# A change to a kernel

A Trainium2 kernel in Tile for eight cores. Each change is traced through the code before it is run; then its result is given, and at the end why.

## The inputs

From the reference program:

~~~python
kernel_name = 'mk_seq_preln_d1_jaxref_r2_58f5d5'
~~~

The reference program's inputs, by name, type and shape, before any split over the cores:

~~~text
L0_attn_hidden_states: bfloat16 [4, 1024, 1024]
L0_attn_Wq: bfloat16 [1024, 1024]
L0_attn_bq: bfloat16 [1024]
L0_attn_Wk: bfloat16 [1024, 1024]
L0_attn_bk: bfloat16 [1024]
L0_attn_Wv: bfloat16 [1024, 1024]
L0_attn_bv: bfloat16 [1024]
L0_ffn_weight: bfloat16 [1024, 1024]
L0_ffn_scale_weight: bfloat16 [1024]
L0_ffn_bias: bfloat16 [1024]
~~~

## The kernel

This version passes the check below.

~~~python
import concourse.bass as bass
from concourse import mybir
from concourse.masks import make_identity
from concourse.libnrt import (
    PhysicalAddress,
    get_dma_mask_from_physical,
    logical_to_physical_core_id,
)
F32 = mybir.dt.float32
BF = mybir.dt.bfloat16
ALU = mybir.AluOpType
ACT = mybir.ActivationFunctionType
AX = mybir.AxisListType
GROUP = [list(range(8))]
HEADS = ("core_b", "hbm")
def input_shard_spec():
    return {
        "L0_attn_hidden_states": ("core_a", HEADS, None),
        "L0_attn_Wq": (None, HEADS),
        "L0_attn_Wk": (None, HEADS),
        "L0_attn_Wv": (None, HEADS),
        "L0_attn_bq": (HEADS,),
        "L0_attn_bk": (HEADS,),
        "L0_ffn_weight": (HEADS, None),
        "L0_ffn_scale_weight": (HEADS,),
    }
def kernel(tc, ins, outs):
    nc = tc.nc
    x = ins["L0_attn_hidden_states"]
    out = outs[0]
    P = 128
    with (
        tc.sbuf_pool(name="const", bufs=1) as cp,
        tc.sbuf_pool(name="work", bufs=1) as wp,
        tc.sbuf_pool(name="stream", bufs=3) as sp,
        tc.psum_pool(name="psum", bufs=2) as pp,
        tc.tile_pool(name="dram", bufs=1, space=bass.MemoryType.DRAM) as dp,
    ):
        def ps(tag, shape, dt, bufs):
            return pp.tile(shape, dt, name=tag, tag=tag, bufs=bufs)
        ident = cp.tile([P, P], BF, name="ident")
        make_identity(nc, ident[:])
        strip = cp.tile([P, 64], BF, name="strip")
        nc.vector.memset(strip[:], 0.0)
        for s in range(2):
            nc.vector.memset(strip[64 * s : 64 * s + 64, 31 + s : 32 + s], 1.0)
        pfx = cp.tile([32, 32], BF, name="pfx")
        forced = cp.tile([32, 256], F32, name="forced")
        iota1 = cp.tile([P, 64], BF, name="iota1")
        mhalf = cp.tile([P, 8], F32, name="mhalf")
        nc.vector.memset(mhalf[:], -0.5)
        warm = cp.tile([P, 8], F32, name="warm")
        nc.scalar.activation(warm[:], mhalf[:], ACT.Exp)
        W = {}
        for k in "qkv":
            W[k] = cp.tile([P, 8, 256], BF, name="w" + k)
        def load_w(k, eng=nc.sync):
            eng.dma_start(out=W[k][:], in_=ins["L0_attn_W" + k].rearrange("(a p) c -> p a c", p=P))
        xo = [[cp.tile([P, 1024], BF, name=f"xo{p}{t}") for t in range(2)] for p in range(2)]
        for p in range(2):
            for t in range(2):
                nc.sync.dma_start(out=xo[p][t][:], in_=x[p, t * P : (t + 1) * P, :])
        load_w("q")
        brow = cp.tile([P, 2, 2], BF, name="brow")
        with nc.allow_non_contiguous_dma(reason="small bias columns"):
            nc.sync.dma_start(out=brow[:, 0, :], in_=ins["L0_attn_bq"].rearrange("(m p) -> p m", p=P))
            nc.sync.dma_start(out=brow[:, 1, :], in_=ins["L0_attn_bk"].rearrange("(m p) -> p m", p=P))
        bcol = cp.tile([P, 2, 2], F32, name="bcol")
        bvb = cp.tile([P, 1024], BF, name="bvb")
        fbb = cp.tile([P, 1024], BF, name="fbb")
        scl_b = cp.tile([P, 2], BF, name="scl_b")
        scl = cp.tile([P, 2], F32, name="scl")
        with nc.allow_non_contiguous_dma(reason="scale columns"):
            nc.sync.dma_start(out=scl_b[:], in_=ins["L0_ffn_scale_weight"].rearrange("(a p) -> p a", p=P))
        wn = sp.tile([P, 2, 1024], BF, name="wn", tag="t4", bufs=3)
        nc.sync.dma_start(out=wn[:], in_=ins["L0_ffn_weight"].rearrange("(t p) c -> p t c", p=P))
        def ln_stats(src):
            st = sp.tile([P, 2, 6], F32, name="st")
            for c in range(2):
                nc.vector.bn_stats(st[:, c, :], src[:, c * 512 : (c + 1) * 512])
            mv = sp.tile([P, 2], F32, name="mv")
            nc.vector.bn_aggr(mv[:], st[:])
            rs2 = sp.tile([P, 1], F32, name="rs2")
            nc.vector.tensor_scalar(mv[:, 1:2], mv[:, 1:2], 1e-5, None, op0=ALU.add)
            nc.gpsimd.tensor_tensor(rs2[:], mv[:, 1:2], mhalf[:, 0:1], op=ALU.pow)
            return mv, rs2
        def ln_apply(src, dst, st, eng=nc.vector):
            mv, rs2 = st
            eng.tensor_scalar(dst, src, mv[:, 0:1], rs2[:, 0:1], op0=ALU.subtract, op1=ALU.mult)
        def transpose8(src, dst3, eng):
            tp = ps("tp", [P, 8, P], BF, 2)
            for a in range(8):
                nc.tensor.transpose(tp[:, a, :], src[:, a * P : (a + 1) * P], ident[:])
            if eng == 2:
                nc.scalar.copy(dst3[:, 0:4], tp[:, 0:4])
                nc.vector.tensor_copy(dst3[:, 4:8], tp[:, 4:8])
            elif eng == 0:
                nc.vector.tensor_copy(dst3, tp[:])
            else:
                nc.scalar.copy(dst3, tp[:])
        QK = sp.tile([P, 8, 1024], BF, name="QK", tag="QK", bufs=1)
        KA1 = cp.tile([65, 4, 1024], BF, name="KA1")
        QAs = [[QK[0:65, 2 * m : 2 * m + 2, :] for m in range(2)],
               [W[k][0:65].rearrange("p a c -> p (a c)").rearrange("p (h q) -> p h q", h=2) for k in "qk"]]
        KAs = [QK[0:65, 4:8, :], KA1[:]]
        pts = [[cp.tile([P, 4, 2, P], BF, name=f"pt{t}{i}") for i in range(2)] for t in range(2)]
        VAs = [cp.tile([P, 8, 4, 65], BF, name=f"VA{i}") for i in range(2)]
        gblk = [cp.tile([P, P], BF, name=f"gblk{i}") for i in range(2)]
        def vkeys(j):
            return slice(j * P - 64, j * P + 64)
        def big(name):
            return sp.tile([P, 8, 1024], BF, name=name, tag="big", bufs=3)
        xnT = {}
        QT = [wp.tile([P, 2, 1024], BF, name=f"QT{i}") for i in range(2)]
        KT = [wp.tile([P, 2, 1024], BF, name=f"KT{i}") for i in range(2)]
        ul = {}
        q2s = [None, None]
        nmx = [wp.tile([P, 4, 8], BF, name=f"nmx{i}") for i in range(2)]
        def group(arm):
            root = arm.logical - arm.logical % 4
            return arm.logical % 4, [logical_to_physical_core_id(root + d) for d in range(4)]
        def ports(src, dst):
            return get_dma_mask_from_physical(src, dst)
        def spread(jobs, ns):
            for arm in tc.SwitchCoreId([mybir.EngineType.Pool], n=128):
                r, peers = group(arm)
                me = int(arm) % 128
                pas = [PhysicalAddress.from_phys(q) for q in peers]
                waits = []
                for sem, dst, pieces, acquire in jobs:
                    srcs = [pieces(d) for d in range(4)]
                    if srcs[0] is srcs[1]:
                        mask = ports(me, me)
                        for q in peers:
                            mask &= ports(me, q)
                        ts = [bass.RemoteDMATransfer(
                            dma_engine_mask=mask, src=srcs[0],
                            dsts=[bass.Dst(dst(r), rid=pa.rid, pnc=pa.pnc, write_sem=sem.sem) for pa in pas])]
                        inc = 4 * bin(mask).count("1")
                    else:
                        ts = []
                        inc = 0
                        for d in range(4):
                            ts.append(bass.RemoteDMATransfer(
                                dma_engine_mask=ports(me, peers[d]) & (0x1111 << d), src=srcs[d],
                                dst=bass.Dst(dst(r), rid=pas[d].rid, pnc=pas[d].pnc, write_sem=sem.sem)))
                            inc += bin(ports(peers[d], me) & (0x1111 << r)).count("1")
                    tcc.remote_dma_fused(ts)
                    waits.append((sem, inc, acquire))
                for sem, inc, acquire in waits:
                    tcc.wait_inc(sem, inc, acquire=acquire if isinstance(acquire, list) else [acquire],
                                 expected_ns=ns)
        def keep_warm(src, n):
            acc = ps("sc", [P, 512], F32, 2)
            for _ in range(n):
                nc.tensor.matmul(acc[:], ident[:], src, start=True, stop=True)
        xns = {}
        def own_stats(p, t):
            xns[p, t] = ln_stats(xo[p][t][:])
        def own_apply(p, t):
            xn = sp.tile([P, 1024], BF, name="xn", tag="xn", bufs=2)
            ln_apply(xo[p][t][:], xn[:], xns[p, t])
            xns[p, t] = xn
        def share_x(p):
            jobs = []
            for t in range(2):
                stg = sp.tile([P, 8, P], BF, name="stg", tag="stg", bufs=3)
                transpose8(xns[p, t][:], stg[:], 1 - t)
                jobs.append((xsem[2 * p + t], lambda r, t=t: xnT[p, t][:, r, :, :], lambda d, v=stg[:]: v, xnT[p, t][:]))
            spread(jobs, 7000)
        def scale_w():
            nc.scalar.copy(scl[:], scl_b[:])
            for t in range(2):
                nc.scalar.activation(wn[:, t, :], wn[:, t, :], ACT.Copy, scale=scl[:, t : t + 1])
        def share_w():
            jobs = []
            for t in range(2):
                stg = sp.tile([P, 8, P], BF, name="stg", tag="stg", bufs=3)
                transpose8(wn[:, t, :], stg[:], 1)
                jobs.append((wsem[t], lambda r, t=t: wTd[r // 2][:, 2 * (r % 2) + t, :, :], lambda d, v=stg[:]: v,
                             [wTd[0][:], wTd[1][:]]))
            spread(jobs, 8000)
        def proj(p, k, bi, dst):
            for o in range(4):
                t, m = (o % 2, o // 2) if k == "k" else (o // 2, o % 2)
                if True:
                    acc = ps("mm", [P, 512], F32, 2)
                    accv = acc[:].rearrange("p (r q) -> p r q", q=P)
                    for a in range(8):
                        nc.tensor.matmul(accv, W[k][:, a, m * P : (m + 1) * P], xnT[p, t][:, :, a, :],
                                         start=a == 0, stop=a == 7)
                        if k == "k" and p and a % 2 and a < 7:
                            yield
                    tv = dst[:, m, :].rearrange("p (r u q) -> p u r q", u=2, q=P)[:, t]
                    nc.scalar.activation(tv, accv, ACT.Identity, bias=bcol[:, bi, m : m + 1])
                    if k == "q":
                        qv = q2s[p][:, m, :].rearrange("p (r u q) -> p u r q", u=2, q=P)[:, t]
                        nc.scalar.activation(qv, accv, ACT.Square, bias=bcol[:, bi, m : m + 1])
                    yield
        def alloc_q2(p):
            q2s[p] = sp.tile([P, 2, 1024], BF, name="q2", tag="t4", bufs=3)
        def do_q(p):
            return proj(p, "q", 0, QT[p])
        def qa(p, m):
            for s in range(2):
                nc.sync.dma_start(out=QAs[p][m][0:64, s, :], in_=QT[p][64 * s : 64 * s + 64, m, :])
        def do_k(p):
            return proj(p, "k", 1, KT[p])
        def ka(p, m):
            for s in range(2):
                nc.sync.dma_start(out=KAs[p][0:64, 2 * m + s, :], in_=KT[p][64 * s : 64 * s + 64, m, :])
        def do_v(p):
            for j in range(8):
                acc = ps("mm", [P, 512], F32, 2)
                for a in range(8):
                    for s in range(2):
                        blk = (7 * s if j == 0 else j - 1 + s)
                        lo = 64 * s if j == 0 else 64 - 64 * s
                        nc.tensor.matmul(acc[64 * s : 64 * s + 64, 0:256], xnT[p, blk % 2][:, blk // 2, a, lo : lo + 64],
                                         W["v"][:, a, :], start=a == 0, stop=a == 7)
                nc.scalar.copy(VAs[p][:, j, :, 0:64], acc[:, 0:256].rearrange("p (h d) -> p h d", d=64))
                yield
        def pass1(p, ms=(0, 1)):
            for m in ms:
                for i in range(4):
                    accs = [ps("sc", [P, 512], F32, 2), ps("gs", [P, 512], F32, 2)]
                    for bb in range(2):
                        b = 2 * i + bb
                        for s in range(2):
                            q = QT[p][64 * s : 64 * s + 64, m, b * P : (b + 1) * P]
                            o = accs[s][:, bb * 256 : (bb + 1) * 256]
                            kk = KT[p][64 * s : 64 * s + 64, m, :]
                            if b == 0:
                                nc.tensor.matmul(o[:, 64:256], q, kk[:, 0:192], start=True, stop=True)
                                nc.tensor.matmul(o[:, 0:64], q, kk[:, 0:64], start=True, stop=True)
                            elif b == 7:
                                nc.tensor.matmul(o[:, 0:192], q, kk[:, 832:1024], start=True, stop=True)
                                nc.tensor.matmul(o[:, 192:256], q, kk[:, 960:1024], start=True, stop=True)
                            else:
                                nc.tensor.matmul(o, q, kk[:, b * P - 64 : b * P + 192], start=True, stop=True)
                    for s in range(2):
                        nc.vector.tensor_reduce(nmx[p][:, 2 * m + s, 2 * i : 2 * i + 2],
                                                accs[s][:].rearrange("p (b k) -> p b k", k=256),
                                                axis=AX.X, op=ALU.max, negate=True)
                    yield
                maxrow(p, m)
        def maxrow(p, m):
            tpm = ps("tp", [P, 8, P], BF, 2)
            nc.tensor.transpose(tpm[0:16, 0, :], nmx[p][:, 2 * m : 2 * m + 2, :].rearrange("p h b -> p (h b)"),
                                ident[:])
            nmT = sp.tile([16, P], BF, name="nmT", bufs=4)
            nc.vector.tensor_copy(nmT[:], tpm[0:16, 0, :])
            nmTs[p, m] = nmT
        nmTs = {}
        def put_max(p, m):
            nc.sync.dma_start(out=QAs[p][m][64:65, :, :].rearrange("o h (b q) -> o (h b) q", q=P),
                              in_=nmTs[p, m][:])
        def pass2(p, h, t):
            VA = VAs[p]
            QA, KA = QAs[p][h // 2], KAs[p]
            pt = pts[t][h % 2]
            for i in range(2):
                acc = ps("sc", [P, 512], F32, 2)
                for c in range(4):
                    b = 4 * i + 2 * (c // 2) + t
                    j = b + c % 2
                    o = acc[:, c * P : (c + 1) * P]
                    q = QA[:, h % 2, b * P : (b + 1) * P]
                    ks = min(max(j * P - 64, 0), 896)
                    nc.tensor.matmul(o, KA[:, h, ks : ks + P], q, start=True, stop=True)
                pv2 = pt[:].rearrange("p a k q -> p (a k q)")[:, i * 512 : (i + 1) * 512]
                if i == t:
                    e = slice(0, P) if t == 0 else slice(3 * P, 4 * P)
                    f = slice(P, 4 * P) if t == 0 else slice(0, 3 * P)
                    hp = slice(64 * t, 64 * t + 64)
                    nc.scalar.activation(pv2[hp, e], acc[hp, e], ACT.Exp, scale=0.125)
                    nc.scalar.activation(pv2[:, f], acc[:, f], ACT.Exp, scale=0.125)
                else:
                    nc.scalar.activation(pv2, acc[:], ACT.Exp, scale=0.125)
            yield
            pvb = ps("mm", [P, 512], F32, 2)
            pv = pvb[:, 0:260].rearrange("p (b d) -> p b d", d=65)
            for r in range(4):
                b = 2 * r + t
                for c in range(2):
                    j = (b + c) % 8
                    nc.tensor.matmul(pv[:, r, :], pt[:, r, c, :], VA[:, j, h, :], start=c == 0, stop=c == 1)
            if p not in ul:
                ul[p] = sp.tile([P, 8, 256], BF, name=f"ul{p}", tag="ul", bufs=1)
            rv = sp.tile([P, 4, 1], F32, name="rv")
            nc.vector.reciprocal(rv[:], pv[:, :, 64:65])
            nc.vector.tensor_tensor(rv[:], rv[:], byt(nmk[:, p, :, h], t), op=ALU.mult)
            nc.vector.tensor_tensor(byt(ul[p][:], t)[:, :, h * 64 : h * 64 + 64], pv[:, :, 0:64],
                                    rv[:].to_broadcast([P, 4, 64]), op=ALU.mult)
            yield
        def byt(v, t):
            return v.rearrange("p (r u) c -> p r u c", u=2)[:, :, t]
        def norms():
            n2 = wp.tile([32, 256], F32, name="n2")
            acc = ps("mm", [P, 512], F32, 2)
            k = 0
            for p in range(2):
                for m in range(2):
                    for c in range(4):
                        o = 8 * c + 4 * p + 2 * m
                        nc.tensor.matmul(acc[0:32, 0:256], strip[:, 31 - o : 63 - o],
                                         q2s[p][:, m, c * 256 : (c + 1) * 256], start=k == 0, stop=k == 15)
                        k += 1
            nc.scalar.copy(n2[:], acc[0:32, 0:256])
            return n2
        idf = cp.tile([64, 64], F32, name="idf")
        rkT = wp.tile([P, 2, 8, 4, 1], BF, name="rkT")
        nmk = wp.tile([P, 2, 8, 4, 1], F32, name="nmk")
        def topk(n2):
            nw = [wp.tile([32, 256], F32, name=f"nw{i}") for i in range(2)]
            def rounds(src, dst):
                for r in range(8):
                    nc.vector.max(dst[:, r * 8 : r * 8 + 8], src[:])
                    if r < 7:
                        nc.vector.match_replace(nw[r % 2][:], dst[:, r * 8 : r * 8 + 8], src[:], -1.0)
                        src = nw[r % 2]
                    yield
            c64 = wp.tile([32, 64], F32, name="c64")
            yield from rounds(n2, c64)
            tc1 = ps("gs", [P, 512], F32, 2)
            nc.tensor.transpose(tc1[0:64, 0:32], c64[:], idf[0:32, 0:32])
            cT = wp.tile([64, 4, 4, 8], F32, name="cT")
            nc.vector.tensor_copy(cT[:], tc1[0:64, 0:32].rearrange("k (c r) -> k c r", r=8).unsqueeze(2)
                                  .to_broadcast([64, 4, 4, 8]))
            tc2 = ps("gs", [P, 512], F32, 2)
            cand = tc2[0:32, 0:256]
            for c in range(4):
                nc.tensor.transpose(cand[:, 64 * c : 64 * c + 64],
                                    cT[:, c].rearrange("k q r -> k (q r)"), idf[:])
            yield
            m8 = wp.tile([32, 64], F32, name="m8")
            yield from rounds(cand, m8)
            mask = nw[0]
            nc.vector.scalar_tensor_tensor(mask[:], n2[:], m8[:, 61:62], forced[:], op0=ALU.is_ge, op1=ALU.max)
            rank = nw[1]
            nc.vector.tensor_tensor_scan(rank[:], mask[:], mask[:], 0.0, op0=ALU.add, op1=ALU.max)
            cnt = wp.tile([32, 1], BF, name="cnt")
            nc.vector.tensor_copy(cnt[:], rank[:, 255:256])
            acc = ps("gs", [P, 512], F32, 2)
            nc.tensor.matmul(acc[0:32, 0:1], pfx[:], cnt[:], start=True, stop=True)
            off = wp.tile([32, 1], F32, name="off")
            nc.vector.tensor_copy(off[:], acc[0:32, 0:1])
            nc.vector.scalar_tensor_tensor(rank[:], rank[:], off[:, 0:1], mask[:], op0=ALU.add, op1=ALU.mult)
            rk = wp.tile([32, 256], BF, name="rk")
            nc.vector.scalar_tensor_tensor(rk[:], rank[:], 64.0, rank[:], op0=ALU.is_le, op1=ALU.mult)
            tpr = ps("tp", [P, 8, P], BF, 2)
            for f in range(2):
                nc.tensor.transpose(tpr[:, f, 0:32], rk[:, f * P : (f + 1) * P], ident[0:32, 0:32])
            for p in range(2):
                nc.vector.tensor_copy(rkT[:, p, :, :, 0].rearrange("q (c f) h -> q f c h", f=2),
                                      tpr[:, 0:2, 0:32].rearrange("q f (c u h) -> q u f c h", u=2, h=4)[:, p])
            nc.vector.tensor_scalar(nmk[:], rkT[:], 0.0, None, op0=ALU.is_equal)
            yield
        Ss = {}
        def onehot(p, m, eng):
            hs = slice(2 * m, 2 * m + 2)
            if p not in Ss:
                Ss[p] = sp.tile([P, 8, 4, 64], BF, name=f"S{p}", tag="S", bufs=1)
            eng.tensor_tensor(Ss[p][:, :, hs], rkT[:, p, :, hs].to_broadcast([P, 8, 2, 64]),
                              iota1[:].unsqueeze(1).unsqueeze(1).to_broadcast([P, 8, 2, 64]), op=ALU.is_equal)
        STs = {}
        def qtok(p, m):
            tpq = ps("tp", [P, 8, P], BF, 2)
            for b in range(8):
                nc.tensor.transpose(tpq[:, b, :], QT[p][:, m, b * P : (b + 1) * P], ident[:])
            Qk = sp.tile([P, 8, P], BF, name="Qk", bufs=4)
            nc.scalar.copy(Qk[:], tpq[:])
            Qks[p, m] = Qk
            yield
        Qks = {}
        def late(i):
            if not lates:
                lates.append(sp.tile([P, 8, 1024], BF, name="late", tag="QK", bufs=1))
            return lates[0][:, i, :]
        lates = []
        def s_t(p, S, m):
            tps = ps("tp", [P, 8, P], BF, 2)
            for b in range(8):
                nc.tensor.transpose(tps[:, b, :], S[:, b, 2 * m : 2 * m + 2, :].rearrange("p h g -> p (h g)"),
                                    ident[:])
            if p:
                ST = late(6 + m).rearrange("p (a q) -> p a q", q=P)
            else:
                ST = sp.tile([P, 8, P], BF, name="ST", bufs=2)[:]
            nc.scalar.copy(ST, tps[:])
            return ST
        def global_a(p, m):
            S = Ss[p]
            Qk = Qks[p, m]
            qg = ps("mm", [P, 512], F32, 2)
            for b in range(8):
                nc.tensor.matmul(qg[:, 0:128], Qk[:, b, :],
                                 S[:, b, 2 * m : 2 * m + 2, :].rearrange("p h g -> p (h g)"),
                                 start=b == 0, stop=b == 7)
            QgT = sp.tile([P, 64], BF, name="QgT", bufs=2)
            for s in range(2):
                nc.vector.tensor_copy(QgT[64 * s : 64 * s + 64, :], qg[64 * s : 64 * s + 64, 64 * s : 64 * s + 64])
            yield
            ST = s_t(p, S, m)
            yield
            gm = sp.tile([P, 2], F32, name="gm", bufs=2)
            accs = []
            for n in range(2):
                acc = ps("gs", [P, 512], F32, 2)
                accs.append(acc)
                for s in range(2):
                    hp = slice(64 * s, 64 * s + 64)
                    nc.tensor.matmul(acc[hp, :], QgT[hp, :], KT[p][hp, m, n * 512 : (n + 1) * 512],
                                     start=True, stop=True)
                nc.vector.tensor_reduce(gm[:, n : n + 1], acc[:], axis=AX.X, op=ALU.max)
            gn = sp.tile([P, 1], F32, name="gn", bufs=2)
            nc.vector.tensor_scalar(gn[:], gm[:, 0:1], gm[:, 1:2], -0.125, op0=ALU.max, op1=ALU.mult)
            yield
            Pg = sp.tile([P, 1024], BF, name="Pg", bufs=2)
            gs = sp.tile([P, 2], F32, name="gs", bufs=2)
            for n in range(2):
                nc.scalar.activation(Pg[:, n * 512 : (n + 1) * 512], accs[n][:], ACT.Exp, bias=gn[:, 0:1],
                                     scale=0.125, accum_out=gs[:, n : n + 1])
            yield
            tpg = ps("tp", [P, 8, P], BF, 2)
            for j in range(8):
                if j == 0:
                    for s in range(2):
                        nc.tensor.transpose(tpg[64 * s : 64 * s + 64, 0, :], Pg[:, 960 * s : 960 * s + 64], ident[:])
                else:
                    nc.tensor.transpose(tpg[:, j, :], Pg[:, vkeys(j)], ident[:])
            PgT = sp.tile([P, 8, P], BF, name="PgT", bufs=2)
            nc.scalar.copy(PgT[:], tpg[:])
            gt = sp.tile([P, 1], F32, name="gt", bufs=2)
            nc.vector.tensor_tensor(gt[:], gs[:, 0:1], gs[:, 1:2], op=ALU.add)
            gr = sp.tile([P, 1], F32, name="gr", bufs=2)
            nc.vector.reciprocal(gr[:], gt[:])
            yield
            gc = ps("mm", [P, 512], F32, 2)
            for j in range(8):
                nc.tensor.matmul(gc[:, 0:128].rearrange("p (h d) -> p h d", d=64), PgT[:, j, :],
                                 VAs[p][:, j, 2 * m : 2 * m + 2, 0:64], start=j == 0, stop=j == 7)
            gb2 = gblk2[p][m]
            for s in range(2):
                hp = slice(64 * s, 64 * s + 64)
                nc.vector.tensor_scalar(gb2[hp, hp], gc[hp, hp], gr[hp, :], None, op0=ALU.mult)
            STs[p, m] = (ST, gb2)
            yield
        gblk2 = [gblk, [cp.tile([P, P], BF, name=f"gblkb{i}") for i in range(2)]]
        xbv = xo
        def addb():
            for p in range(2):
                for t in range(2):
                    nc.gpsimd.tensor_tensor(xbv[p][t][:], xo[p][t][:], bvb[:], op=ALU.add)
                    yield
        def combine(p, t):
            snd = sp.tile([P, 4, 256], BF, name="snd", tag="stg", bufs=3)
            for m in range(2):
                ST, gb2 = STs[p, m]
                sc = ps("mm", [P, 512], F32, 2)
                for r in range(4):
                    nc.tensor.matmul(sc[:, r * P : (r + 1) * P], ST[:, 2 * r + t, :], gb2[:], start=True, stop=True)
                nc.vector.tensor_tensor(snd[:, :, m * P : (m + 1) * P], sc[:].rearrange("p (b f) -> p b f", f=P),
                                        byt(ul[p][:], t)[:, :, m * P : (m + 1) * P], op=ALU.add)
                yield
            spread([(csem[2 * p + t], lambda r: rcv[p][t][:, r, :], lambda d: snd[:, d, :], rcv[p][t][:])], 4000)
        wT = []
        def prep_w():
            for i in range(2):
                wT.append(sp.tile([P, 4, 8, P], BF, name=f"wT{i}", tag="xnT", bufs=4))
                nc.sync.dma_start(out=wT[i][:], in_=wTd[i][:])
        def ffn_in(p, j):
            x1t = late(j)
            eng = nc.vector if p else nc.gpsimd
            eng.tensor_tensor(x1t, rcv[p][j][:].rearrange("p r f -> p (r f)"), xbv[p][j][:], op=ALU.add)
            yield
            st = ln_stats(x1t)
            yield
            xn2 = sp.tile([P, 1024], BF, name="xn2", tag="xn", bufs=2)
            if p:
                ln_apply(x1t, xn2[:], st)
            else:
                mv, rs2 = st
                nb = sp.tile([P, 1], F32, name="nb")
                nc.vector.tensor_scalar(nb[:], mv[:, 0:1], rs2[:, 0:1], -1.0, op0=ALU.mult, op1=ALU.mult)
                nc.scalar.activation(xn2[:], x1t, ACT.Identity, bias=nb[:, 0:1], scale=rs2[:, 0:1])
            ffst[p, j] = [xn2]
            yield
            x1b = sp.tile([P, 1024], F32, name="x1b", tag="t4", bufs=3)
            nc.gpsimd.tensor_tensor(x1b[:], x1t, fbb[:], op=ALU.add)
            ffst[p, j].append(x1b)
            yield
        ffst = {}
        obs = {}
        NEAR = (5, 6, 7)
        def ffn_tile(p, j):
            xn2 = ffst[p, j][0]
            x2T = late(2 + j).rearrange("p (a q) -> p a q", q=P)
            transpose8(xn2[:], x2T, 2 if p else 1 - j)
            yield
            ob = late(4 + j).rearrange("p (h c) -> p h c", c=512)
            obs[p, j] = ob
            for hf in range(2):
                acc = ps("mm" if (p, j, hf) == (0, 1, 0) else "gs", [P, 512], F32, 2)
                hs = slice(hf * 512, (hf + 1) * 512)
                for a in range(8):
                    nc.tensor.matmul(acc[:].rearrange("p (o q) -> p o q", q=P), x2T[:, a, :], wT[hf][:, :, a, :],
                                     start=a == 0, stop=a == 7)
                    if a % 2 and a < 7:
                        yield
                nc.vector.tensor_tensor(ob[:, hf, :], acc[:], ffst[p, j][1][:, hs], op=ALU.add)
                yield
        def send(p, j, hf, part=(1, 0)):
            hs = slice(hf * 512, (hf + 1) * 512)
            k = 4 * p + 2 * j + hf
            for arm in tc.SwitchCoreId([mybir.EngineType.Pool, mybir.EngineType.SP], n=128):
                r = arm.logical % 8
                root = arm.logical - r
                dst = logical_to_physical_core_id(root)
                if r and 1 in part:
                    pa = PhysicalAddress.from_phys(dst)
                    tcc.remote_dma(land[k][:, r - 1, :] if k in NEAR else land[k][r], obs[p, j][:, hf, :], remote_sem=osem[k], pid=pa.pnc,
                                   routing_id=pa.rid, dma_engine_mask=ports(int(arm) % 128, dst))
                elif not r and 0 in part:
                    inc = sum(bin(ports(logical_to_physical_core_id(root + o), dst)).count("1") for o in range(1, 8))
                    nc.sync.dma_start(out=out[p][j * P : (j + 1) * P, hs], in_=obs[p, j][:, hf, :])
                    tcc.wait_inc(osem[k], inc, acquire=[land[k][:]])
                    for g in range(2):
                        o = out[2 * g + p].rearrange("(r u q) c -> u r q c", r=4, u=2)[j]
                        lo = 1 - g
                        if k in NEAR:
                            nc.sync.dma_start(out=o[lo:, :, hs].rearrange("r q c -> q r c"),
                                              in_=land[k][:, 4 * g + lo - 1 : 4 * g + 3, :])
                        else:
                            nc.sync.dma_start(out=o[lo:, :, hs], in_=land[k][4 * g + lo : 4 * g + 4])
        def sends(p, j):
            for hf in range(2):
                send(p, j, hf)
        def run(*gens):
            gens = [iter(g) for g in gens]
            while gens:
                for g in list(gens):
                    if next(g, END) is END:
                        gens.remove(g)
        def chain(*gens):
            for g in gens:
                yield from g
        def call(f, *a):
            f(*a)
            yield
        def idle(n):
            for _ in range(n):
                yield
        END = object()
        def step(order):
            for o in order:
                if isinstance(o, tuple):
                    send(*o)
                else:
                    next(o, END)
        def late_loads():
            nc.sync.dma_start(out=bvb[:], in_=ins["L0_attn_bv"][:].partition_broadcast(P))
            nc.sync.dma_start(out=fbb[:], in_=ins["L0_ffn_bias"][:].partition_broadcast(P))
        wTd = [dp.tile([P, 4, 8, P], BF, name=f"wTd{i}") for i in range(2)]
        rcv = [[wp.tile([P, 4, 256], BF, name=f"rcv{p}{m}") for m in range(2)] for p in range(2)]
        land = [wp.tile([P, 7, 512], BF, name=f"land{k}") if k in NEAR else dp.tile([8, P, 512], BF, name=f"land{k}")
                for k in range(8)]
        for p in range(2):
            for t in range(2):
                xnT[p, t] = sp.tile([P, 4, 8, P], BF, name=f"xnT{p}{t}", tag="xnT", bufs=4)
        def setup():
            nc.vector.tensor_copy(idf[:], ident[0:64, 0:64])
            nc.vector.memset(pfx[:], 0.0)
            for c in (8, 16, 24):
                nc.vector.tensor_tensor(pfx[:, c:32], pfx[:, c:32], ident[0:32, 0 : 32 - c], op=ALU.add)
            nc.vector.memset(forced[:], 0.0)
            nc.vector.memset(forced[:, 255:256], 1.0)
            nc.vector.memset(forced[0:24, 255:256], 0.0)
            nc.vector.memset(forced[0:8, 0:1], 1.0)
            nc.gpsimd.iota(iota1[:], pattern=[[1, 64]], base=1, channel_multiplier=0,
                           allow_small_or_imprecise_dtypes=True)
            nc.vector.tensor_copy(bcol[:], brow[:])
            for p in range(2):
                nc.gpsimd.memset(KAs[p][64:65, :, :], 1.0)
            for i in range(2):
                nc.gpsimd.memset(pts[0][i][64:128, 0, 0, :], 0.0)
                nc.gpsimd.memset(pts[1][i][0:64, 3, 1, :], 0.0)
            for t in VAs:
                nc.gpsimd.memset(t[:, :, :, 64:65], 1.0)
            for t in gblk:
                nc.gpsimd.memset(t[:], 0.0)
            for t in gblk2[1]:
                nc.gpsimd.memset(t[:], 0.0)
        with (
            tc.manual_schedule(engines={mybir.EngineType.Pool, mybir.EngineType.SP}),
            tc.collective(replica_groups=GROUP, shared_outs=[t[:] for t in (*xnT.values(), *rcv[0], *rcv[1], *land, *wTd)], sems=18,
                          alternate_barrier_sems=True) as tcc,
        ):
            xsem, csem, osem = tcc.sems[0:4], tcc.sems[4:8], tcc.sems[8:16]
            wsem = tcc.sems[16:18]
            alloc_q2(0)
            alloc_q2(1)
            with tc.manual_schedule(engines={mybir.EngineType.DVE, mybir.EngineType.PE, mybir.EngineType.Activation}):
                own_stats(0, 0)
                own_stats(0, 1)
                own_apply(0, 0)
                own_apply(0, 1)
                share_x(0)
                keep_warm(xo[0][0][:, 0:512], 8)
                own_stats(1, 0)
                own_stats(1, 1)
                own_apply(1, 0)
                own_apply(1, 1)
                scale_w()
                share_x(1)
                setup()
                q0 = do_q(0)
                next(q0)
                load_w("k", nc.scalar)
                load_w("v", nc.scalar)
                run(q0)
                share_w()
                for m in range(2):
                    qa(0, m)
                run(do_q(1))
            late_loads()
            run(addb())
            n2 = norms()
            with tc.manual_schedule(engines={mybir.EngineType.DVE}):
                tk = topk(n2)
                for _ in range(9):
                    next(tk)
                k0, k1, v0 = do_k(0), do_k(1), do_v(0)
                next(k0)
                next(k0)
                next(tk)
                run(k0)
                for m in range(2):
                    ka(0, m)
                for _ in range(8):
                    next(tk)
                    next(v0)
                run(qtok(0, 0))
                run(v0)
                run(tk)
            with tc.manual_schedule(engines={mybir.EngineType.DVE, mybir.EngineType.PE, mybir.EngineType.Activation}):
                prep_w()
                pa, pb, kq = pass1(0, (0,)), pass1(0, (1,)), k1
                oh = {(p, m): call(onehot, p, m, nc.vector) for p in range(2) for m in range(2)}
                pm = {(p, m): call(put_max, p, m) for p in range(2) for m in range(2)}
                qt = {(p, m): qtok(p, m) for p in range(2) for m in range(2)}
                u = {(t, h): pass2(0, h, t) for t in range(2) for h in range(4)}
                a0, a1, a2, a3 = (u[0, h] for h in range(4))
                b0, b1, b2, b3 = (u[1, h] for h in range(4))
                g0, g1 = global_a(0, 0), global_a(0, 1)
                c0, c1 = combine(0, 0), combine(0, 1)
                def late_ka():
                    for m in range(2):
                        ka(1, m)
                        qa(1, m)
                v = do_v(1)
                step([pa, kq, kq, pa, kq, kq, qt[0, 1], pa, kq, kq, pa, kq, kq, pa, pm[0, 0], oh[0, 0], pb, kq, g0, g0, pb, kq,
                      g0, oh[0, 1], kq, kq, g0, a0, g1, g1, pb, kq, kq, g0, pb, kq, kq, g1, g1, v, pb, pm[0, 1], call(late_ka),
                      a1, g1, a0, g0, v, a2, a1, g1, a3, v, a2, a3, c0, c0, c0])
                pa, pb = pass1(1, (0,)), pass1(1, (1,))
                ffi = {(p, t): ffn_in(p, t) for p in range(2) for t in range(2)}
                fft = {(p, t): ffn_tile(p, t) for p in range(2) for t in range(2)}
                e, f, y, k = (fft[p, t] for p in range(2) for t in range(2))
                h0, h1, i0, i1 = (ffi[p, t] for p in range(2) for t in range(2))
                g0, g1 = global_a(1, 0), global_a(1, 1)
                step([oh[1, 0], h0, b0, qt[1, 0], pa, v, b1, g0, b0, pa, v, qt[1, 1], b1, pa, v, b2, pa, b2, pa, pm[1, 0], b3,
                      g0, g0, v, g0, h0, b3, c1, h0, c1, c1, oh[1, 1], h0, h1, v, g0, e, g1])
                a0, a1, a2, a3 = (pass2(1, h, 0) for h in range(4))
                b0, b1, b2, b3 = (pass2(1, h, 1) for h in range(4))
                d0, d1 = combine(1, 0), combine(1, 1)
                w = call(keep_warm, wT[0][:, 0, 0:4, :], 12)
                step([pb, e, e, g0, g1, pb, e, e, a0, (0, 0, 0, [1]), pb, e, e, a0, h1, pb, e, e, (0, 0, 1, [1]), h1, h1,
                      pb, pm[1, 1], (0, 0, 0, [0]), (0, 0, 1, [0]), g1, g1, a1, f, g1, a2, a1, f, f, g1, f, f, (0, 1, 0), a3, a2, a3, d0, d0, d0,
                      b0, f, b1, b0, f, b2, b1, f, b3, b2, f, (0, 1, 1), b3, d1, d1, d1,
                      i0, i0, i0, i0, w, y, y, y, i1, i1, y, y, (1, 0, 0), i1, i1, y, y, k, y, y, (1, 0, 1),
                      k, k, k, k, (1, 1, 0), k, k, k, k, (1, 1, 1), k])
~~~

## The check

Each version is built for the chip and then run in the instruction-level simulator with its race detector on. The run must end, and the outputs must be finite and agree with the reference within bounds. A version can fail by a data race, a semaphore race, a deadlock, NaN or inf, wrong values, a read of memory that it has not written, or a refusal by the build. The simulator fills memory that was never written with NaN and refuses most reads of bytes that still belong to an earlier tile. Tile gives a tile its slot at its first write; tiles of one tag take their slots in the order in which the code first writes them, while other ready work may be reordered; a deadlock over slots is found when the kernel is built.

## Change 1, to the kernel above

~~~diff
--- before.py
+++ after.py
@@ -470,7 +470,7 @@
                 wT.append(sp.tile([P, 4, 8, P], BF, name=f"wT{i}", tag="xnT", bufs=4))
                 nc.sync.dma_start(out=wT[i][:], in_=wTd[i][:])
         def ffn_in(p, j):
-            x1t = late(j)
+            x1t = sp.tile([P, 1024], BF, name="x1t", bufs=2)[:]
             eng = nc.vector if p else nc.gpsimd
             eng.tensor_tensor(x1t, rcv[p][j][:].rearrange("p r f -> p (r f)"), xbv[p][j][:], op=ALU.add)
             yield
@@ -668,14 +668,14 @@
                 e, f, y, k = (fft[p, t] for p in range(2) for t in range(2))
                 h0, h1, i0, i1 = (ffi[p, t] for p in range(2) for t in range(2))
                 g0, g1 = global_a(1, 0), global_a(1, 1)
-                step([oh[1, 0], h0, b0, qt[1, 0], pa, v, b1, g0, b0, pa, v, qt[1, 1], b1, pa, v, b2, pa, b2, pa, pm[1, 0], b3,
-                      g0, g0, v, g0, h0, b3, c1, h0, c1, c1, oh[1, 1], h0, h1, v, g0, e, g1])
+                step([oh[1, 0], h0, b0, qt[1, 0], pa, v, b1, g0, b0, pa, v, qt[1, 1], b1, pa, v, b2, h0, pa, b2, b3, g0, g0, g0, h0,
+                      pa, pm[1, 0], oh[1, 1], v, g1, pb, b3, c1, e, pb, c1, c1, h0, h1, e, e, v, g0])
                 a0, a1, a2, a3 = (pass2(1, h, 0) for h in range(4))
                 b0, b1, b2, b3 = (pass2(1, h, 1) for h in range(4))
                 d0, d1 = combine(1, 0), combine(1, 1)
                 w = call(keep_warm, wT[0][:, 0, 0:4, :], 12)
-                step([pb, e, e, g0, g1, pb, e, e, a0, (0, 0, 0, [1]), pb, e, e, a0, h1, pb, e, e, (0, 0, 1, [1]), h1, h1,
-                      pb, pm[1, 1], (0, 0, 0, [0]), (0, 0, 1, [0]), g1, g1, a1, f, g1, a2, a1, f, f, g1, f, f, (0, 1, 0), a3, a2, a3, d0, d0, d0,
+                step([pb, e, e, (0, 0, 0, [1]), a0, h1, g1, pb, e, e, h1, h1, a0, g0, e, e, (0, 0, 1, [1]), f, g1, pb, pm[1, 1],
+                      (0, 0, 0, [0]), (0, 0, 1, [0]), g1, a1, f, f, g1, a1, a2, f, f, (0, 1, 0), g1, a3, a2, a3, d0, d0, d0,
                       b0, f, b1, b0, f, b2, b1, f, b3, b2, f, (0, 1, 1), b3, d1, d1, d1,
                       i0, i0, i0, i0, w, y, y, y, i1, i1, y, y, (1, 0, 0), i1, i1, y, y, k, y, y, (1, 0, 1),
                       k, k, k, k, (1, 1, 0), k, k, k, k, (1, 1, 1), k])
~~~

### Trace

1. Hunks.
 - `ffn_in`: `x1t` leaves slice `late(j)` (tag QK, bufs=1) for a new stream tag "x1t", [P,1024] BF, bufs=2.
 - First `step`: reordered. `h0` runs earlier, `oh[1,1]` and one `g1` move, two `pb` and two more `e` enter.
 - Second `step`: the matching calls leave; `e`, `f`, `g1`, `h1`, sends and `pm[1,1]` are reordered.

2. Space. The tag adds 2×2048 = 4096 B.
 - const: W 12288, xo 8192, KA1 8192, pts 8192, VAs 8320, bvb/fbb 4096, small tiles about 3072: 52352.
 - work: QT/KT 16384, rcv 8192, land 3×7168 = 21504, the rest 5184: 51264.
 - stream: t4 12288, QK 16384, xnT 32768, xn 4096, stg 6144, Qk 8192, ul/S/ST/Pg/PgT 20480, small about 2176: 102528. `big` is never called.
 - Total 206144, now 210240. The Trainium skill's SBUF page leaves about 208 KiB = 212992 after the DMA scratch. It fits with about 2.7 KB, thin but positive.

3. Does every generator still get its trips?
 - `v`: 3 earlier + 5 = 8.
 - `e`: 3 + 6 = 9, and `ffn_tile` yields 1+4+4.
 - `pa`: 5, the fifth being `maxrow`, directly before `pm[1,0]`.
 - `pb`: 2 + 3 = 5, the fifth before `pm[1,1]`.
 - `g0`: 5 + 1 = 6; `g1`: 1 + 5 = 6.
 - `h0`: 4; `h1`: 1 + 3.
 - `f`: 5 before `(0, 1, 0)`, then 4 before `(0, 1, 1)`.
 All complete.

4. When is `late` first written, and is QK free then? Formerly `h0` wrote it. Now it is `g0` trip 2, `nc.scalar.copy(ST, tps[:])` into `late(6)`. The last QK readers are `pass2(0,h,1)` trip 1; the order `b2, b3, g0, g0` puts b3's score matmuls ahead. `e` writes `late(2)` later still. No reader of QK stands behind the first write.

5. Why could `h0` trip 2 not stall? `ln_stats(x1t)` is now written ahead of b3 trip 1. With `late` that would have waited for QK, but the own slot needs only rcv and xbv. `c0` ended with its spread wait in the preceding step. The Pool pow follows its own add. No cycle.

6. Does tag x1t run out? Four tiles, two slots. i0 takes h0's slot, whose last reader is the Pool add into `x1b` (h0 trip 4); i1 takes h1's likewise. Both are long before i0. Later reads by `transpose8` use `xn2`, not `x1t`.

7. Are two gs slots enough?
 - `g0` trip 3 takes two, trip 4 frees them next in the list; pa trip 4 is before, pb after.
 - `e` trip 2 holds one until trip 5; pb trip 3 takes the other and reduces it at once.
 - pb trip 4 precedes e trip 6, which holds one until trip 9.
 - `g1` trip 3 then takes two and holds them across `pb, pm[1, 1]`. Would that pb need gs? It is trip 5: the loop over i ended at trip 4, so only `maxrow` runs, in tag tp. `g1` trip 4 releases both before any f reaches hf1.
 The suspected slot cycle does not exist.

8. mm slots: f's first half holds one over trips 2 to 5; between them a1 trip 2 takes the second and consumes it. `g1` trip 6 comes after trip 5. tp tiles are copied out within their call.

9. Inputs before use.
 - `oh[1,1]` precedes `g1` trip 1; `qt[1,1]` ran earlier.
 - VAs[1] is complete by v's last trip, before `g0` trip 6.
 - b3 trip 2 precedes `c1`; c1 trip 3 spreads before h1 trip 1 reads rcv[0][1].
 - h0 trip 3 makes `xn2` before e trip 1; h0 trip 4 makes `x1b` before e trip 5; h1 trips 3 and 4 precede f.
 - `pm[1,1]` precedes a2, the first user of QAs[1][1].
 - ul[1] first writes at a0 trip 2, after c1 read ul[0].

10. Sends. `(0,0,0,[1])` follows e trip 5, `(0,0,1,[1])` follows trip 9, each half being ready. The root waits only at `[0]`, after both. Pool's h1 adds stand before the second send, so f is not held behind it. Peers' sends need nothing from the root after c1's spread, as far as the sends with p = 0 go.

11. New operands: Pool and DVE adds, `bn_stats` and activation read plain SBUF BF, as the slice was. No PSUM operand reaches Pool.

12. Weighing: the riskiest new access is `g1` holding both gs slots over a pb; it closes because `maxrow(p, m)` is all that remains. Residual doubts are the thin SBUF margin and unseen builder reserve. Forecast: it should pass.

Verdict before the run: it passes the check (chance of passing: 87 in 100).

### Result

The version passed the check.

## Why change 1 passed

A near version deadlocked:

~~~text
concourse.bass_interp.DeadlockException: Deadlock detected!
Tile late_2969 (needed by I-2970, InstTensorTensor from kernel.py::475) is waiting for a slot of tag 'QK' of pool 'stream' (bufs=1); all of that tag's slots are held by QK_147.
Tile gs_3196 (needed by I-3197, InstMatmult from kernel.py::413) is waiting for a slot of tag 'gs' (without tag= or offset=, a tile's tag is its name) of pool 'psum' (bufs=2); all of that tag's slots are held by gs_3159, gs_3192.
If the tiles on a line above must be live at the same time, raise bufs= for their tag or give some of them another tag.
[cut]
~~~

From that version to this one:

~~~diff
--- before.py
+++ after.py
@@ -471,5 +471,5 @@
                 nc.sync.dma_start(out=wT[i][:], in_=wTd[i][:])
         def ffn_in(p, j):
-            x1t = late(j)
+            x1t = sp.tile([P, 1024], BF, name="x1t", bufs=2)[:]
             eng = nc.vector if p else nc.gpsimd
             eng.tensor_tensor(x1t, rcv[p][j][:].rearrange("p r f -> p (r f)"), xbv[p][j][:], op=ALU.add)
@@ -669,6 +669,6 @@
                 h0, h1, i0, i1 = (ffi[p, t] for p in range(2) for t in range(2))
                 g0, g1 = global_a(1, 0), global_a(1, 1)
-                step([oh[1, 0], h0, b0, qt[1, 0], pa, v, b1, g0, b0, pa, v, qt[1, 1], b1, pa, v, h0, b2, pa, g0, b2, g0, g0, h0,
-                      pa, pm[1, 0], oh[1, 1], b3, v, g1, pb, b3, c1, e, pb, c1, c1, h0, h1, e, e, v, g0])
+                step([oh[1, 0], h0, b0, qt[1, 0], pa, v, b1, g0, b0, pa, v, qt[1, 1], b1, pa, v, b2, h0, pa, b2, b3, g0, g0, g0, h0,
+                      pa, pm[1, 0], oh[1, 1], v, g1, pb, b3, c1, e, pb, c1, c1, h0, h1, e, e, v, g0])
                 a0, a1, a2, a3 = (pass2(1, h, 0) for h in range(4))
                 b0, b1, b2, b3 = (pass2(1, h, 1) for h in range(4))
~~~

The weakest place is `h0` trip 2, `ln_stats(x1t)` on the manually ordered vector engine, which the list now puts before `b3` trip 1. `b3` trip 1 holds the last score matmuls that read QK, and the tag has one buffer. `x1t = sp.tile([P, 1024], BF, name="x1t", bufs=2)[:]` gives the tile its own tag, so the statistics need only the Pool add.

The near version kept `late(j)` and put `h0` before `b2, pa, g0, b2, g0, g0`, with `b3` only afterwards. Its message names late_2969, wanted by the add at 475 and kept out by QK_147. The vector engine then stops at the statistics. Behind them the `pa` trip 4 reductions cannot run, so its `gs` tile stays held (gs_3159: the message numbers tiles and instructions in one sequence, and the calls from that tile to gs_3192 account for the 33 numbers between them). `g0` trip 3 takes the other slot (gs_3192, followed by its two matmuls and its reduction) and needs gs_3196. The tensor engine stops there, before `b3`, and QK is never released.

This version also puts `b3` ahead of `g0, g0, g0`, so the first write to the QK slot, `nc.scalar.copy(ST, tps[:])` into `late(6 + m)`, follows the last readers in program order. Which of the two edits alone would be enough was not run. The rule, that a tag has only its `bufs` slots and each stays taken until its holder is released, with each manually scheduled engine in written order, comes from the code and the message.

On a chip. No chip run of this version is shown, and a pass in the simulator leaves that open.

The trace in hindsight. The forecast was right. Steps 4 and 5 decided it: step 4 placed the first QK-slot write after `b3`, and step 5 said that with `late` the statistics "would have waited for QK, but the own slot needs only rcv and xbv", which is where the near version's cycle starts. Step 7 checked the `gs` tag that closed that cycle.

The recounts agree: 206144 bytes before, 210240 after, about 2.7 KB below about 208 KiB; generator trips 8, 9, 5, 5, 6, 6, 4, 4, 9.

Step 2 rests on an unseen builder reserve, and the pass settles that doubt for this build. Step 10's "Peers' sends need nothing from the root" was not tied to a printed line; the pass settles it for the simulator only.

To carry over. When a reordered schedule moves an engine's read of a tile ahead of the last readers of the previous holder of its single-buffer tag, follow that engine's later work to see whether those readers wait on it; also recheck who writes the tag first once the tile gets its own slot.
